# A change to a kernel

A Trainium2 kernel in Tile for eight cores. Each change is traced through the code before it is run; then its result is given, and at the end why.

## The inputs

From the reference program:

~~~python
kernel_name = 'mk_sandwich_d1_jaxref_r8_4fcaf9'
~~~

The reference program's inputs, by name, type and shape, before any split over the cores:

~~~text
L0_attn_x: bfloat16 [32, 256, 128]
L0_attn_in_proj_w: bfloat16 [128, 512]
L0_attn_conv_w: bfloat16 [256, 1, 3]
L0_attn_conv_b: bfloat16 [256]
L0_attn_x_proj_w: bfloat16 [256, 288]
L0_attn_dt_proj_w: bfloat16 [256, 256]
L0_attn_dt_proj_b: bfloat16 [256]
L0_attn_out_proj_w: bfloat16 [256, 128]
L0_attn_A_log: bfloat16 [256, 16]
L0_attn_D_param: bfloat16 [256]
L0_ffn_gate_w: bfloat16 [16, 128]
L0_ffn_Wg: bfloat16 [16, 256, 128]
L0_ffn_Wu: bfloat16 [16, 256, 128]
L0_ffn_Wd: bfloat16 [16, 128, 256]
L0_ffn_Ws_g: bfloat16 [256, 128]
L0_ffn_Ws_u: bfloat16 [256, 128]
L0_ffn_Ws_d: bfloat16 [128, 256]
~~~

## The kernel

This version passes the check below.

~~~python
import numpy as np
import ml_dtypes
from concourse import mybir
import concourse.bass as bass
A = mybir.AluOpType
F = mybir.ActivationFunctionType
X = mybir.AxisListType.X
BF = mybir.dt.bfloat16
F32 = mybir.dt.float32
U32 = mybir.dt.uint32
def input_shard_spec():
    return {"L0_attn_x": (("core_a", "core_b", "hbm"), None, None)}
def kernel(tc, ins, outs):
    nc = tc.nc
    out = outs[0]
    I = {k.replace("L0_attn_", "").replace("L0_ffn_", ""): v for k, v in ins.items()}
    bf = ml_dtypes.bfloat16
    eye = np.eye(128, dtype=np.float32)
    cb_np = np.zeros((128, 128 + 32), np.float32)
    cb_np[:, :128] = eye
    cb_np[:, 128:160] = np.arange(1, 33)[None, :]
    const_b = nc.inline_tensor(cb_np.astype(bf), name="const_b")
    cf_np = np.zeros((128, 128 + 8 + 4 + 4), np.float32)
    cf_np[:, 140:144] = -0.5
    cf_np[:, :128] = eye
    cf_np[:, 128:136] = (np.arange(128)[:, None] % 8 == np.arange(8)[None])
    cf_np[:, 136:140] = (np.arange(128)[:, None] // 32 == np.arange(4)[None])
    const_f = nc.inline_tensor(cf_np, name="const_f")
    with tc.sbuf_pool(name="w", bufs=1) as wp, \
            tc.sbuf_pool(name="a", bufs=2) as ap_, \
            tc.sbuf_pool(name="po", bufs=1) as po, \
            tc.sbuf_pool(name="sc", bufs=3) as sp, \
            tc.psum_pool(name="rep", bufs=2) as prep_, \
            tc.psum_pool(name="yp", bufs=1) as pyp, \
            tc.psum_pool(name="mi", bufs=3) as pm:
        V, S, G, T = nc.vector, nc.scalar, nc.gpsimd, nc.tensor
        xall = wp.tile([128, 8, 128], BF, name="xall")
        xv = I["x"].rearrange("b (p s) d -> p b (s d)", s=2)
        xw = xall[:].rearrange("p (b s) d -> p b (s d)", s=2)
        nc.sync.dma_start(out=xw[:, 0:2], in_=xv[:, 0:2])
        cw = wp.tile([128, 256, 3], BF, name="cw")
        nc.scalar.dma_start(out=cw[:].rearrange("p c k -> p (c k)"),
                          in_=I["conv_w"].rearrange("c o k -> o (c k)").to_broadcast([128, 768]))
        win = wp.tile([128, 512], BF, name="win")
        nc.scalar.dma_start(out=win[:], in_=I["in_proj_w"][:, :])
        alog = wp.tile([128, 2, 16], BF, name="alog")
        nc.sync.dma_start(out=alog[:], in_=I["A_log"].rearrange("(k p) n -> p k n", p=128))
        cb = wp.tile([128, 160], BF, name="cb")
        nc.sync.dma_start(out=cb[:], in_=const_b[:, :])
        cf = wp.tile([128, 144], F32, name="cf")
        nc.scalar.dma_start(out=cf[:], in_=const_f[:, :])
        wx = wp.tile([128, 2, 288], BF, name="wx")
        nc.sync.dma_start(out=wx[:], in_=I["x_proj_w"].rearrange("(k p) n -> p k n", p=128))
        wdt = wp.tile([128, 2, 256], BF, name="wdt")
        nc.sync.dma_start(out=wdt[:], in_=I["dt_proj_w"].rearrange("(k p) n -> p k n", p=128))
        cbr = wp.tile([1, 256], BF, name="cbr")
        nc.scalar.dma_start(out=cbr[:], in_=I["conv_b"].rearrange("(o c) -> o c", o=1))
        vecs = wp.tile([128, 2, 2], BF, name="vecs")
        with nc.allow_non_contiguous_dma(reason="tiny"):
            for i, k in enumerate(("dt_proj_b", "D_param")):
                nc.sync.dma_start(out=vecs[:, i, :], in_=I[k].rearrange("(k p) -> p k", p=128))
        wxT = wp.tile([128, 2, 256], BF, name="wxT")
        nc.sync.dma_start_transpose(out=wxT[:], in_=I["x_proj_w"][:, 0:256])
        nc.sync.dma_start(out=xw[:, 2:4], in_=xv[:, 2:4])
        wob = wp.tile([128, 8, 2, 128], BF, name="wob")
        G.memset(wob[:].rearrange("p a b c -> p (a b c)").bitcast(F32), 0.0)
        wgT = wp.tile([128, 16, 256], BF, name="wgT")
        wuT = wp.tile([128, 16, 256], BF, name="wuT")
        wdT = wp.tile([128, 2, 16, 128], BF, name="wdT")
        wsT = wp.tile([128, 2, 256], BF, name="wsT")
        wsd = wp.tile([128, 2, 128], BF, name="wsd")
        gwT = wp.tile([128, 16], BF, name="gwT")
        def small_loads():
            for j in range(4):
                nc.sync.dma_start(out=wob[32 * j:32 * j + 32, :, j % 2, :],
                                  in_=I["out_proj_w"].rearrange("(g e) m -> g e m", e=8))
            nc.sync.dma_start_transpose(out=gwT[:], in_=I["gate_w"][:, :])
            nc.sync.dma_start_transpose(out=wsT[:, 0, :], in_=I["Ws_g"][:, :])
            nc.sync.dma_start_transpose(out=wsT[:, 1, :], in_=I["Ws_u"][:, :])
            nc.sync.dma_start_transpose(out=wsd[:], in_=I["Ws_d"][:, :])
        def big_load(i, after):
            hf, e0 = i // 3, 8 * (i // 3)
            if i % 3 < 2:
                w_ = (wgT, wuT)[i % 3]
                S.copy(w_[0:1, e0, 0:1], after)
                nc.sync.dma_start_transpose(out=w_[:, e0:e0 + 8].rearrange("p e f -> p (e f)"),
                                            in_=I[("Wg", "Wu")[i % 3]][e0:e0 + 8].rearrange("e f d -> (e f) d"))
            else:
                for k in range(2):
                    S.copy(wdT[0:1, k, e0, 0:1], after)
                for k in range(2):
                    nc.sync.dma_start_transpose(
                        out=wdT[:, k, e0:e0 + 8].rearrange("p e m -> p (e m)"),
                        in_=I["Wd"][e0:e0 + 8].rearrange("e f d -> (e f) d")[:, 128 * k:128 * k + 128])
        idb = cb[:, 0:128]
        iota = cb[:, 128:160]
        idf = cf[:, 0:128]
        mask8 = cf[:, 128:136]
        mask4 = cf[:, 136:140]
        neghalf = cf[:, 140:144]
        blank = wp.tile([128, 512], BF, name="blank")
        V.memset(blank[:], 0.0)
        def spin(dst, n):
            for _ in range(n):
                T.matmul(dst, lhsT=blank[:, 0:128], rhs=blank[:], start=True, stop=True)
        ones = wp.tile([1, 512], BF, name="ones")
        G.memset(ones[:], 1.0)
        ones32 = wp.tile([32, 256], BF, name="ones32")
        G.memset(ones32[:], 1.0)
        NB, TC = 4, 64
        NT = 256 // TC
        das = [wp.tile([128, 8, 2, TC + 1], F32, name=f"da{i}") for i in range(NB)]
        bbs = [wp.tile([128, 8, 2, TC + 1], BF, name=f"bb{i}") for i in range(NB)]
        for i in range(NB):
            G.memset(das[i][:, :, :, 0:1], 0.0)
            G.memset(bbs[i][:, :, :, 0:1], 0.0)
        dscr = [[nc.dram_tensor(f"dscr{hb}{k}", [NT, 8, 16, 2 * TC], BF) for k in range(2)] for hb in range(2)]
        def ln_stats(srcs, n, eps=1e-5):
            st = ap_.tile([128, n, 6], F32, name="st", bufs=4)
            mv = ap_.tile([128, n, 2], F32, name="mv", bufs=4)
            for i, s_ in enumerate(srcs):
                V.bn_stats(out=st[:, i, :], in_=s_)
            for i in range(n):
                V.bn_aggr(out=mv[:, i, :], in_=st[:, i, :])
            rs = ap_.tile([128, n], F32, name="rs", bufs=4)
            V.tensor_scalar(rs[:], mv[:, :, 1], eps, None, A.add)
            G.tensor_tensor(rs[:], rs[:], neghalf[:, :n], A.pow)
            return mv, rs
        def nmr(mv, rs):
            nm = ap_.tile([128, 4], F32, name="nm", bufs=4)
            V.scalar_tensor_tensor(nm[:, :mv.shape[1]], mv[:, :, 0], -1.0, rs[:], A.mult, A.mult)
            return nm
        def norm(dst, src, mv, rs, i, nm=None):
            if nm is not None and i % 2:
                S.activation(dst, src, F.Identity, bias=nm[:, i:i + 1], scale=rs[:, i:i + 1])
            else:
                V.tensor_scalar(dst, src, mv[:, i, 0:1], rs[:, i:i + 1], A.subtract, A.mult)
        def ln1_stats(hb):
            Ds[hb]["ln1"] = ln_stats([xall[:, 4 * hb + j, :] for j in range(4)], 4)
        def ln1(hb):
            D = Ds[hb]
            mv, rs = D["ln1"]
            xn = ap_.tile([128, 4, 128], BF, name="xn")
            xnT = ap_.tile([128, 2, 258], BF, name="xnT")
            G.memset(xnT[:, :, 0:258:257], 0.0)
            ps = pm.tile([128, 4, 128], BF, name="m")
            nm = nmr(mv, rs) if hb else None
            for j in range(4):
                if hb:
                    S.activation(xn[:, j, :], xall[:, 4 + j, :], F.Identity, bias=nm[:, j:j + 1], scale=rs[:, j:j + 1])
                else:
                    norm(xn[:, j, :], xall[:, j, :], mv, rs, j)
                T.transpose(ps[:, j, :], xn[:, j, :], idb)
            S.copy(xnT[:, :, 1:257].rearrange("p b (t s) -> p b s t", s=2), ps[:].rearrange("p (b s) t -> p b s t", b=2))
            D["xnT"] = xnT
            yield
        Ds = [{}, {}]
        aneg = wp.tile([128, 2, 16], F32, name="aneg")
        winh = wp.tile([128, 512], BF, name="winh")
        wk = wp.tile([128, 3, 256], BF, name="wk")
        def prep_conv():
            V.tensor_scalar(aneg[:], alog[:], 75.0, None, A.min)
            S.activation(aneg[:], aneg[:], F.Exp)
            V.tensor_scalar(winh[:], win[:], 0.5, None, A.mult)
            for k in range(3):
                V.tensor_tensor(wk[:, k, :], winh[:, 0:256], cw[:, :, k], A.mult)
            V.tensor_scalar(cbr[:], cbr[:], 0.5, None, A.mult)
        def pre_a(hb, prep=None):
            D = Ds[hb]
            xnT = D["xnT"]
            u = D["u"] = ap_.tile([128, 2, 512], BF, name="u")
            us = []
            for m in range(2):
                ps = pm.tile([128, 512], F32, name="m")
                T.matmul(ps[:], lhsT=cbr[:, 128 * m:128 * m + 128], rhs=ones[:], start=True, stop=False)
                for k in range(3):
                    T.matmul(ps[:], lhsT=wk[:, k, 128 * m:128 * m + 128], rhs=xnT[:, :, k:k + 256],
                             start=False, stop=(k == 2))
                t_ = sp.tile([128, 512], BF, name="t_")
                S.activation(t_[:], ps[:], F.Tanh)
                us.append((t_, ps))
            yield
            if hb:
                yield
            for m in range(2):
                V.scalar_tensor_tensor(u[:, m, :], us[m][0][:], 1.0, us[m][1][:], A.add, A.mult)
            dt_ = D["dt"] = ap_.tile([128, 2, 512], BF, name="dt_")
            for m in range(2):
                ps = pm.tile([128, 512], F32, name="m")
                for k in range(2):
                    T.matmul(ps[:], lhsT=w2[:, k, 128 * m:128 * m + 128], rhs=u[:, k, :], start=(k == 0), stop=(k == 1))
                S.activation(dt_[:, m, :], ps[:], F.Softplus, bias=vf[:, 0, m:m + 1])
            yield
            if hb:
                yield
            bc = [D.setdefault("br", ap_.tile([128, 512], BF, name="br")), D.setdefault("cr", ap_.tile([128, 512], BF, name="cr"))]
            def bcr(s_):
                ps = pm.tile([128, 512], F32, name="m")
                for k in range(2):
                    T.matmul(ps[:], lhsT=wbr[:, k, s_].rearrange("p n e -> p (n e)"), rhs=u[:, k, :],
                             start=(k == 0), stop=(k == 1))
                (V.tensor_copy if hb == 0 else S.copy)(bc[s_][:], ps[:])
            dtu = D["dtu"] = ap_.tile([128, 2, NT, 2, TC], BF, name="dtu")
            for k in range(2):
                V.tensor_tensor(dtu[:, k].rearrange("p h b t -> p b h t"),
                                dt_[:, k, :].rearrange("p (b h t) -> p b h t", b=2, h=NT),
                                u[:, k, :].rearrange("p (b h t) -> p b h t", b=2, h=NT), A.mult)
            if prep:
                prep(0)
            bcr(0)
            if prep:
                prep(1)
            def keep(th):
                for k in range(2):
                    if (hb, th, k) != (0, 0, 0):
                        nc.sync.dma_start(out=dscr[hb][k][th].rearrange("e g t -> g e t"),
                                          in_=dtu[:, k, th].rearrange("p b t -> p (b t)"))
            D["keep"] = keep
            keep(0)
            yield
            bcr(1)
            if hb:
                for th in range(1, NT):
                    keep(th)
            yield
        def pre_g(hb):
            D = Ds[hb]
            gs = D["gs"] = ap_.tile([128, 8, 128], BF, name="gs")
            qs = []
            for q in range(2):
                ps = pm.tile([128, 4, 128], F32, name="m")
                for e in range(4):
                    for j in range(4):
                        T.matmul(ps[32 * j:32 * j + 32, e, :], lhsT=winh[:, 256 + 4 * q + e:512:8],
                                 rhs=D["xnT"][:, j // 2, 1 + j % 2:257 + j % 2:2],
                                 start=True, stop=True, tile_position=(0, 32 * j))
                t_ = sp.tile([128, 4, 128], BF, name="t_")
                S.activation(t_[:], ps[:], F.Tanh)
                qs.append((t_, ps))
            yield
            yield
            for q, (t_, ps) in enumerate(qs):
                V.scalar_tensor_tensor(gs[:, 4 * q:4 * q + 4, :], t_[:], 1.0, ps[:], A.add, A.mult)
        def pre_c(hb):
            D = Ds[hb]
            cbk = D["cbk"] = ap_.tile([128, 8, 512], BF, name="cbk")
            for e in range(8):
                S.activation(cbk[:, e, :], D["cr"][:], F.Copy, scale=mask8[:, e:e + 1])
                if e % 4 == 3:
                    yield
        last_b = [None]
        hh = {}
        def prep(n, part=None):
            hb, th, q = n // 16, n // 4 % 4, n % 4
            D = Ds[hb]
            if q == 0:
                hh[hb, th] = ap_.tile([128, 32, 2, TC + 1], BF, name="h")
            k, g0 = q // 2, 8 * (q % 2)
            da, b_ = das[n % NB], bbs[n % NB]
            def reps(sel, src):
                ps = prep_.tile([128, 8, 2, TC], F32, name="r")
                for i in range(8):
                    T.matmul(ps[:, i], lhsT=sel[:, g0 + i].rearrange("p n e -> p (n e)"), rhs=src, start=True, stop=True)
                return ps
            if part != 1:
                if q % 2 == 0:
                    ur = D["ur", k] = ap_.tile([128, 16, 2, TC], BF, name="urd", bufs=4)
                    if n != 0:
                        nc.sync.dma_start(out=ur[:].rearrange("p g b t -> p g (b t)"),
                                          in_=dscr[hb][k][th:th + 1].to_broadcast([16, 8, 16, 2 * TC]))
                if n < 2:
                    D["up"] = up = reps(selU, D["dtu"][:, k, th])
            if part == 0:
                return
            if n == 1:
                S.copy(D["ur", k][:, g0:g0 + 8], up[:])
            ps = reps(selA[:, k], D["dt"][:, k, :].rearrange("p (b h t) -> p b h t", b=2, h=NT)[:, :, th, :])
            S.activation(da[:, :, :, 1:TC + 1], ps[:], F.Exp)
            if n == 0:
                V.tensor_copy(D["ur", k][:, g0:g0 + 8], D["up"][:])
            urv = D["ur", k][:, g0:g0 + 8]
            brv = D["br"][:].rearrange("p (b h t) -> p b h t", b=2, h=NT)[:, None, :, th, :].to_broadcast([128, 8, 2, TC])
            if th > 0:
                S.copy(b_[:, :, :, 0:1], hh[hb, th - 1][:, 8 * q:8 * q + 8, :, TC:TC + 1])
            elif hb == 1:
                S.copy(b_[:, :, :, 0:1], blank[:, 0:16].rearrange("p (g b o) -> p g b o", b=2, o=1))
            if n in (16, 18, 20):
                D["late", n] = lambda: V.tensor_tensor(b_[:, :, :, 1:TC + 1], urv, brv, A.mult)
            else:
                last_b[0] = (V if n < 2 else G).tensor_tensor(b_[:, :, :, 1:TC + 1], urv, brv, A.mult)
        def run(n):
            hb, th, q = n // 16, n // 4 % 4, n % 4
            if ("late", n) in Ds[hb]:
                Ds[hb]["late", n]()
            V.tensor_tensor_scan(hh[hb, th][:, 8 * q:8 * q + 8].rearrange("p g b t -> p (g b t)"),
                                 das[n % NB][:].rearrange("p g b t -> p (g b t)"),
                                 bbs[n % NB][:].rearrange("p g b t -> p (g b t)"), 0.0, A.mult, A.add)
        vf = wp.tile([128, 2, 2], F32, name="vf")
        anb = wp.tile([128, 2, 16], BF, name="anb")
        idv = idb.rearrange("p (g e) -> p g e", e=8)
        selU = wp.tile([128, 16, 16, 8], BF, name="selU")
        selA = wp.tile([128, 2, 16, 16, 8], BF, name="selA")
        selD = wp.tile([128, 2, 8, 32], BF, name="selD")
        wbr = wp.tile([128, 2, 2, 16, 8], BF, name="wbr")
        w2 = wp.tile([128, 2, 256], BF, name="w2")
        G.memset(selD[:], 0.0)
        def prep_w():
            V.tensor_scalar(anb[:], aneg[:], -1.0, None, A.mult)
            G.tensor_copy(selU[:, 0:8], idv[:, 0:8, None, :].to_broadcast([128, 8, 16, 8]))
            for k in range(2):
                for g in range(0, 16, 8):
                    G.tensor_tensor(selA[:, k, g:g + 8], idv[:, g:g + 8, None, :].to_broadcast([128, 8, 16, 8]),
                                    anb[:, k, None, :, None].to_broadcast([128, 8, 16, 8]), A.mult)
                    if k == g == 0:
                        G.tensor_copy(selU[:, 8:16], idv[:, 8:16, None, :].to_broadcast([128, 8, 16, 8]))
            ps = pm.tile([128, 2, 256], F32, name="m")
            for m in range(2):
                for k in range(2):
                    T.matmul(ps[:, m, :], lhsT=wxT[:, k, 128 * m:128 * m + 128], rhs=wdt[:, k, :],
                             start=(k == 0), stop=(k == 1))
            V.tensor_copy(w2[:], ps[:])
            for k in range(2):
                V.tensor_copy(wbr[:, k], wx[:, k, 256:288].rearrange("p (s n) -> p s n", s=2)[:, :, :, None]
                              .to_broadcast([128, 2, 16, 8]))
            V.tensor_copy(vf[:], vecs[:])
            for k in range(2):
                V.tensor_scalar(selD[:, k, :, 16 * k:16 * k + 16], idb.rearrange("p (g e) -> p e g", e=8),
                                vf[:, 1, k:k + 1], None, A.mult)
        def contract(hb, th):
            D, h = Ds[hb], hh[hb, th]
            cbk, u = D["cbk"], D["u"]
            R = TC // 2
            if th == 0:
                D["gy"] = po.tile([128, 8, NT, R], BF, name="gy")
            y = pyp.tile([128, R, 8], F32, name="y")
            for e in range(8):
                for k in range(2):
                    for j in range(4):
                        c = 256 * (j // 2) + TC * th + j % 2
                        T.matmul(y[32 * j:32 * j + 32, :, e], lhsT=selD[:, k, e, :],
                                 rhs=u[:, k, c:c + TC - 1:2], start=(e == 0 and k == 0), stop=False,
                                 tile_position=(0, 32 * j), skip_group_check=True)
            if (hb, th) == (1, 3):
                yield
            for r in range(R):
                if r == R // 2:
                    yield
                for j in range(4):
                    b, t = j // 2, 2 * r + j % 2
                    T.matmul(y[32 * j:32 * j + 32, r, :], lhsT=h[:, :, b, 1 + t],
                             rhs=cbk[:, :, 256 * b + TC * th + t], start=False, stop=True,
                             tile_position=(0, 32 * j), skip_group_check=True)
            yield
            yield
            V.tensor_tensor(D["gy"][:, :, th, :], y[:].rearrange("p t e -> p e t"),
                            D["gs"][:, :, R * th:R * th + R], A.mult)
        def post(hb):
            D = Ds[hb]
            def PS(shape, dt=F32, big=False):
                return prep_.tile(shape, dt, name="r") if hb and big else pm.tile(shape, dt, name="m")
            def PT(name, shape, dt=BF, bufs=2):
                return po.tile(shape, dt, name=name, bufs=bufs)
            gy = D["gy"]
            if hb:
                os_ = [prep_.tile([128, 2, 512], F32, name="r") for _ in range(2)]
                oj = [os_[j // 2][:, j % 2, 0:128] for j in range(4)]
                for e in range(8):
                    for j in range(4):
                        T.matmul(oj[j], lhsT=gy[32 * j:32 * j + 32, e].rearrange("p h t -> p (h t)"),
                                 rhs=wob[32 * j:32 * j + 32, e, j % 2, :], start=(e == 0), stop=(e == 7),
                                 tile_position=(32 * j, 0))
            else:
                os_ = [pm.tile([128, 2, 128], F32, name="m") for _ in range(2)]
                oj = [os_[j // 2][:, j % 2, :] for j in range(4)]
                for e in range(8):
                    for i in range(2):
                        T.matmul(os_[i][:].rearrange("p j m -> p (j m)"),
                                 lhsT=gy[64 * i:64 * i + 64, e].rearrange("p h t -> p (h t)"),
                                 rhs=wob[64 * i:64 * i + 64, e].rearrange("p j m -> p (j m)"),
                                 start=(e == 0), stop=(e == 7), tile_position=(64 * i, 0))
            yield
            yield
            groups = ((0, 1), (2, 3)) if hb else ((0, 1, 2, 3),)
            x1 = PT("x1", [128, 4, 128], F32)
            xm = PT("xm", [128, 4, 128], F32)
            xn = PT("xn2", [128, 4, 128])
            xT = PT("xT2", [128, 4, 128])
            ps = PS([128, 4, 128], BF)
            st1 = [ln_stats([oj[j] for j in gr], len(gr)) for gr in groups]
            yield
            st2 = []
            for gr, (mv, rs) in zip(groups, st1):
                nm = nmr(mv, rs)
                for i, j in enumerate(gr):
                    if i % 2 == 0:
                        V.tensor_scalar(xm[:, j, :], xall[:, 4 * hb + j, :], nm[:, i:i + 1], None, A.add)
                    else:
                        S.activation(xm[:, j, :], xall[:, 4 * hb + j, :], F.Identity, bias=nm[:, i:i + 1])
                for i, j in enumerate(gr):
                    V.scalar_tensor_tensor(x1[:, j, :], oj[j], rs[:, i:i + 1], xm[:, j, :], A.mult, A.add)
                st2.append(ln_stats([x1[:, j, :] for j in gr], len(gr)))
            yield
            for gr, (mv, rs) in zip(groups, st2):
                nm = nmr(mv, rs)
                for i, j in enumerate(gr):
                    if hb:
                        norm(xn[:, j, :], x1[:, j, :], mv, rs, i, nm)
                    else:
                        S.activation(xn[:, j, :], x1[:, j, :], F.Identity, bias=nm[:, i:i + 1], scale=rs[:, i:i + 1])
                for j in gr[::2] + gr[1::2]:
                    T.transpose(ps[:, j, :], xn[:, j, :], idb)
            S.copy(xT[:], ps[:])
            lg = PS([128, 4, 16])
            for j in range(4):
                T.matmul(lg[:, j, :], lhsT=xT[:, j, :], rhs=gwT[:], start=True, stop=True)
            yield
            yield
            mx = PT("mx", [128, 4], F32)
            V.tensor_reduce(mx[:], lg[:], axis=X, op=A.max)
            sc = PT("sc", [128, 4, 16], F32)
            V.tensor_tensor(sc[:], lg[:], mx[:, :, None].to_broadcast([128, 4, 16]), A.subtract)
            S.activation(sc[:], sc[:], F.Exp)
            hsh = PT("hsh", [128, 2, 512])
            sh = []
            def shared():
                for f in range(2):
                    pg = PS([128, 512], F32, True)
                    pu = PS([128, 512])
                    for i, p_ in ((0, pg), (1, pu)):
                        T.matmul(p_[:], lhsT=wsT[:, i, 128 * f:128 * f + 128], rhs=xT[:].rearrange("p j t -> p (j t)"),
                                 start=True, stop=True)
                    ge = sp.tile([128, 512], BF, name="ge")
                    up = sp.tile([128, 512], BF, name="t_")
                    S.activation(ge[:], pg[:], F.Gelu)
                    S.copy(up[:], pu[:])
                    sh.append((ge, up))
                if hb:
                    shared2()
            def shared2():
                for f, (ge, up) in enumerate(sh):
                    (G if hb else V).tensor_tensor(hsh[:, f, :], ge[:], up[:], A.mult)
            yield
            sm = PT("sm", [128, 4], F32)
            V.tensor_reduce(sm[:], sc[:], axis=X, op=A.add)
            V.reciprocal(sm[:], sm[:])
            scr = PT("scr", [128, 2, 2, 16], F32)
            V.tensor_tensor(scr[:].rearrange("p s b e -> p b s e"), sc[:].rearrange("p (b s) e -> p b s e", b=2),
                            sm[:].rearrange("p (b s) -> p b s", b=2)[:, :, :, None].to_broadcast([128, 2, 2, 16]), A.mult)
            cur = PS([32, 128, 2])
            for s_ in range(2):
                T.transpose(cur[:, :, s_], scr[:, s_].rearrange("p b e -> p (b e)"), idf)
            cur = cur[:].rearrange("p t s -> p (t s)")
            scb = PT("scb", [128, 2, 2, 16])
            S.copy(scb[:], scr[:])
            if hb:
                yield
                shared()
            yield
            for r in range(4):
                m8 = PT("m8", [32, 8], F32)
                V.max(m8[:], cur)
                nx = PT("tk", [32, 256], F32)
                V.match_replace(nx[:], m8[:], cur, -1.0)
                cur = nx[:]
            pick = PT("tk", [32, 256], F32)
            V.tensor_scalar(pick[:], cur, 0.0, None, A.is_lt)
            pos = PT("tk", [32, 256], F32)
            V.tensor_tensor_scan(pos[:], ones32[:], pick[:], 0.0, A.mult, A.add)
            slot = PT("slot", [32, 256], BF)
            V.tensor_tensor(slot[:], pos[:], pick[:], A.mult)
            ps = PS([128, 2, 2, 16], BF)
            for s_ in range(2):
                T.transpose(ps[:, s_].rearrange("p b e -> p (b e)"), slot[:, s_:256:2], idb[:32, :32])
            yield
            slt = PT("slt", [128, 2, 2, 16])
            V.tensor_copy(slt[:], ps[:])
            P = PT("P", [128, 2, 2, 16, 32], bufs=1)
            xg = PT("xg", [128, 16, 2, 32], bufs=1)
            pt = PT("pt", [128, 8, 2, 128], bufs=1)
            gps = []
            def turn(b):
                ps = PS([128, 4, 2, 128], BF, True)
                for eg in range(4):
                    for s_ in range(2):
                        T.transpose(ps[:, eg, s_, :], P[:, b, s_, 4 * eg:4 * eg + 4].rearrange("p e c -> p (e c)"), idb)
                return ps
            tps = []
            for b in range(2):
                V.tensor_tensor(P[:, b], slt[:, :, b, :, None].to_broadcast([128, 2, 16, 32]),
                                iota[:, None, None, :].to_broadcast([128, 2, 16, 32]), A.is_equal)
                ps = PS([128, 512])
                for s_ in range(2):
                    T.matmul(ps[:], lhsT=xn[:, 2 * b + s_, :], rhs=P[:, b, s_].rearrange("p e c -> p (e c)"),
                             start=(s_ == 0), stop=(s_ == 1))
                gps.append(ps)
            if hb:
                tps.append(turn(0))
                yield
            for b in range(2):
                (S.copy if b == 0 or not hb else V.tensor_copy)(xg[:, :, b, :], gps[b][:].rearrange("p (e c) -> p e c", c=32))
            fo = pyp.tile([128, 4, 128], F32, name="y") if hb else None
            if not hb:
                shared()
                yield
            def fo_shared():
                for j in range(4):
                    for f in range(2):
                        T.matmul(fo[:, j, :], lhsT=hsh[:, f, 128 * j:128 * j + 128], rhs=wsd[:, f, :],
                                 start=(f == 0 and j == 0), stop=False, skip_group_check=True)
            wps = [None]
            def weigh():
                wps = PS([128, 8, 4])
                for b in range(2):
                    for eg in range(4):
                        for s_ in range(2):
                            T.matmul(wps[:, 4 * b + eg, :], lhsT=P[:, b, s_, 4 * eg:4 * eg + 4].rearrange("p e c -> p (e c)"),
                                     rhs=scb[:, s_, b, 4 * eg:4 * eg + 4], start=(s_ == 0), stop=(s_ == 1))
                wm = PT("wm", [128, 8, 4], F32)
                V.tensor_tensor(wm[:], wps[:], mask4[:, None, :].to_broadcast([128, 8, 4]), A.mult)
                iw = PT("iw", [128, 8], F32)
                V.tensor_reduce(iw[:], wm[:], axis=X, op=A.add)
                return iw
            hs = PT("hs", [128, 16, 2, 64], bufs=1)
            gu = {}
            def stage(eg):
                pg = PS([128, 4, 2, 64], F32, True) if eg < 3 or hb else prep_.tile([128, 4, 2, 64], F32, name="r")
                pu = PS([128, 4, 2, 64]) if eg < 3 or hb else prep_.tile([128, 4, 2, 64], F32, name="r")
                for w_, p_ in ((wgT, pg), (wuT, pu)):
                    for e4 in range(4):
                        for f in range(2):
                            T.matmul(p_[:, e4, f, :], lhsT=w_[:, 4 * eg + e4, 128 * f:128 * f + 128],
                                     rhs=xg[:, 4 * eg + e4].rearrange("p b c -> p (b c)"), start=True, stop=True)
                ge = sp.tile([128, 4, 2, 64], BF, name="ge")
                S.activation(ge[:], pg[:], F.Gelu)
                gu[eg] = ge, pu
            def mulhs(eg):
                ge, pu = gu[eg]
                V.tensor_tensor(hs[:, 4 * eg:4 * eg + 4], ge[:], pu[:], A.mult)
            if hb:
                yield
                stage(0)
                S.copy(pt[:, 0:4], tps[0][:])
                mulhs(0)
                stage(1)
                mulhs(1)
                stage(2)
                S.copy(pt[:, 4:8], turn(1)[:])
                iw = weigh()
                fo_shared()
                mulhs(2)
                stage(3)
                mulhs(3)
            else:
                stage(0)
                S.copy(pt[:, 0:4], turn(0)[:])
                yield
                shared2()
                mulhs(0)
                yield
                stage(1)
                yield
                mulhs(1)
                stage(2)
                stage(3)
                S.activation(PT("warm", [128, 1], F32)[:], blank[:, 0:1], F.Exp)
                yield
                mulhs(2)
                S.copy(pt[:, 4:8], turn(1)[:])
                yield
                mulhs(3)
                iw = weigh()
            eo = PT("eo", [128, 8, 128], bufs=1)
            eps = [PS([128, 4, 128]) for b in range(2)]
            for eg in range(4):
                for b in range(2):
                    for f in range(2):
                        for e4 in range(4):
                            T.matmul(eps[b][32 * e4:32 * e4 + 32, eg, :], lhsT=hs[:, 4 * eg + e4, f, 32 * b:32 * b + 32],
                                     rhs=wdT[:, f, 4 * eg + e4, :], start=(f == 0), stop=(f == 1),
                                     tile_position=(0, 32 * e4), skip_group_check=True)
            yield
            for b in range(2):
                if hb and b:
                    for eg in range(4):
                        if eg < 3:
                            S.activation(eo[:, 4 + eg, :], eps[b][:, eg, :], F.Copy, scale=iw[:, 4 + eg:5 + eg])
                        else:
                            V.tensor_scalar(eo[:, 4 + eg, :], eps[b][:, eg, :], iw[:, 4 + eg:5 + eg], None, A.mult)
                elif hb:
                    V.tensor_tensor(eo[:, 4 * b:4 * b + 4, :], eps[b][:],
                                    iw[:, 4 * b:4 * b + 4, None].to_broadcast([128, 4, 128]), A.mult)
                else:
                    for eg in range(4):
                        S.activation(eo[:, 4 * b + eg, :], eps[b][:, eg, :], F.Copy, scale=iw[:, 4 * b + eg:4 * b + eg + 1])
            if not hb:
                yield
                fo = PS([128, 4, 128])
                fo_shared()
            for j in range(4):
                for eg in range(4):
                    T.matmul(fo[:, j, :], lhsT=pt[:, 4 * (j // 2) + eg, j % 2, :],
                             rhs=eo[:, 4 * (j // 2) + eg, :], start=False, stop=(eg == 3), skip_group_check=True)
            yield
            st3 = [ln_stats([fo[:, j, :] for j in gr], len(gr)) for gr in groups]
            yield
            mine = D["mine"] = PT("mine", [128, 4, 128])
            xm = PT("xm", [128, 4, 128], F32)
            for gr, (mv, rs) in zip(groups, st3):
                nm = nmr(mv, rs)
                for i, j in enumerate(gr):
                    if i % 2 == 0:
                        S.activation(xm[:, j, :], x1[:, j, :], F.Identity, bias=nm[:, i:i + 1])
                    else:
                        V.tensor_scalar(xm[:, j, :], x1[:, j, :], nm[:, i:i + 1], None, A.add)
                for i, j in (list(enumerate(gr))[1::2] + list(enumerate(gr))[::2]):
                    V.scalar_tensor_tensor(mine[:, j, :], fo[:, j, :], rs[:, i:i + 1], xm[:, j, :], A.mult, A.add)
        def send(hb, mine):
            every = [ap_.tile([128, 8, 256], BF, name="urd", bufs=4) for b in range(2)]
            ov = out.rearrange("(r b) (p s) d -> p r b (s d)", r=8, s=2)
            with tc.collective(replica_groups=[list(range(8))], shared_outs=[e_[:] for e_ in every], sems=2) as cc:
                for b in range(2):
                    cc.remote_dma_broadcast_einops(every[b][:], mine[:, 2 * b:2 * b + 2].rearrange("p j m -> p (j m)"),
                                                   remote_sem=cc.sems[b], repeat="R p f -> S p R f")
                for b in range(2):
                    cc.wait_inc(cc.sems[b], 16, acquire=[every[b][:]])
            for b in range(2):
                (nc.scalar if b and hb else nc.sync).dma_start(out=ov[:, :, 2 * hb + b], in_=every[b][:])
        def go(*gens):
            for g_ in gens:
                for _ in g_:
                    pass
        def chain(*fs):
            for f_ in fs:
                g_ = f_()
                if g_ is not None:
                    yield from g_
        def cc(hb, th):
            return lambda: contract(hb, th)
        EN = {mybir.EngineType.DVE, mybir.EngineType.PE, mybir.EngineType.Activation}
        with tc.manual_schedule(engines=EN):
            spin(pm.tile([128, 512], F32, name="m")[:], 15)
            ln1_stats(0)
            prep_conv()
            go(ln1(0))
            prep_w()
            pa = pre_a(0, lambda p=0: prep(0, p))
            next(pa), next(pa)
            ln1_stats(1)
            next(pa)
            def go_on():
                go(pa)
            run(0)
            prep(1)
            go_on()
            prep(2)
            prep(3)
            for th in range(1, NT):
                Ds[0]["keep"](th)
            prep(4)
            side = {}
            def at(n, g_):
                side.setdefault(n, []).append(g_)
            at(0, pre_c(0))
            at(1, chain(small_loads))
            at(2, pre_g(0))
            at(4, contract(0, 0))
            at(3, ln1(1))
            for i, n in enumerate((4, 5, 6, 18, 19, 20)):
                at(n, chain(lambda i=i, n=n: big_load(i, Ds[n // 16]["cr"][0:1, i:i + 1])))
            at(6, pre_a(1))
            at(8, contract(0, 1))
            at(12, contract(0, 2))
            at(12, pre_g(1))
            at(13, pre_c(1))
            p0 = chain(cc(0, 3), lambda: post(0))
            at(15, p0)
            at(20, contract(1, 0))
            at(24, contract(1, 1))
            at(27, contract(1, 2))
            B = chain(cc(1, 3), lambda: post(1))
            live = []
            FREEZE = 29
            for n in range(32):
                if n:
                    run(n)
                if n and n + NB < 32:
                    prep(n + NB)
                live += side.pop(n, [])
                if n == 31:
                    next(B)
                live = [g_ for g_ in live if (g_ is p0 and n >= FREEZE) or next(g_, live) is not live]
            tc.hold_ready_signals([list(range(8))], last_b[0].ins)
            live = [g_ for g_ in live if g_ is not p0]
            go(*live)
            for c in "BBBABABBBABABBBAABBABABASBBBB":
                if c == "S":
                    send(0, Ds[0]["mine"])
                else:
                    next(B if c == "B" else p0, None)
            go(p0, B)
            send(1, Ds[1]["mine"])
~~~

## The check

Each version is built for the chip and then run in the instruction-level simulator with its race detector on. The run must end, and the outputs must be finite and agree with the reference within bounds. A version can fail by a data race, a semaphore race, a deadlock, NaN or inf, wrong values, a read of memory that it has not written, or a refusal by the build. The simulator fills memory that was never written with NaN and refuses most reads of bytes that still belong to an earlier tile. Tile gives a tile its slot at its first write; tiles of one tag take their slots in the order in which the code first writes them, while other ready work may be reordered; a deadlock over slots is found when the kernel is built. The race detector takes semaphore waits and drains, with what follows from them, as order. Queue order serves between TensorE's matmuls and transposes, except in the row-tile case below; on another engine it does not order a compute instruction's write after an earlier compute instruction's read, whatever the distance. It also counts as data races, when nothing orders them, two engines on one PSUM bank and 32-partition quadrant, reads included; two matmuls from different row tiles of one tiling mode into one bank and quadrant; and two Pool instructions in which different Q7 cores both read or both write the same 16 partitions, the cores being counted from each operand's start partition. A wait on an engine's compute instruction covers its earlier compute instructions. Most reads of SBUF or PSUM bytes last written under another tensor's name are refused, padding included.

## Change 1, to the kernel above

~~~diff
--- before.py
+++ after.py
@@ -70,7 +70,9 @@
         wsT = wp.tile([128, 2, 256], BF, name="wsT")
         wsd = wp.tile([128, 2, 128], BF, name="wsd")
         gwT = wp.tile([128, 16], BF, name="gwT")
+        iota2 = wp.tile([128, 32, 16], BF, name="iota2")
         def small_loads():
+            G.tensor_copy(iota2[:], iota[:, :, None].to_broadcast([128, 32, 16]))
             for j in range(4):
                 nc.sync.dma_start(out=wob[32 * j:32 * j + 32, :, j % 2, :],
                                   in_=I["out_proj_w"].rearrange("(g e) m -> g e m", e=8))
@@ -351,7 +353,8 @@
                              rhs=cbk[:, :, 256 * b + TC * th + t], start=False, stop=True,
                              tile_position=(0, 32 * j), skip_group_check=True)
             yield
-            yield
+            if (hb, th) != (1, 1):
+                yield
             V.tensor_tensor(D["gy"][:, :, th, :], y[:].rearrange("p t e -> p e t"),
                             D["gs"][:, :, R * th:R * th + R], A.mult)
         def post(hb):
@@ -474,7 +477,7 @@
             yield
             slt = PT("slt", [128, 2, 2, 16])
             V.tensor_copy(slt[:], ps[:])
-            P = PT("P", [128, 2, 2, 16, 32], bufs=1)
+            P = PT("P", [128, 2, 2, 32, 16], bufs=1)
             xg = PT("xg", [128, 16, 2, 32], bufs=1)
             pt = PT("pt", [128, 8, 2, 128], bufs=1)
             gps = []
@@ -482,22 +485,22 @@
                 ps = PS([128, 4, 2, 128], BF, True)
                 for eg in range(4):
                     for s_ in range(2):
-                        T.transpose(ps[:, eg, s_, :], P[:, b, s_, 4 * eg:4 * eg + 4].rearrange("p e c -> p (e c)"), idb)
+                        T.transpose(ps[:, eg, s_, :], P[:, b, s_, :, 4 * eg:4 * eg + 4].rearrange("p c e -> p e c"), idb)
                 return ps
             tps = []
             for b in range(2):
-                V.tensor_tensor(P[:, b], slt[:, :, b, :, None].to_broadcast([128, 2, 16, 32]),
-                                iota[:, None, None, :].to_broadcast([128, 2, 16, 32]), A.is_equal)
+                V.tensor_tensor(P[:, b], slt[:, :, b, None, :].to_broadcast([128, 2, 32, 16]),
+                                iota2[:, None].to_broadcast([128, 2, 32, 16]), A.is_equal)
                 ps = PS([128, 512])
                 for s_ in range(2):
-                    T.matmul(ps[:], lhsT=xn[:, 2 * b + s_, :], rhs=P[:, b, s_].rearrange("p e c -> p (e c)"),
+                    T.matmul(ps[:], lhsT=xn[:, 2 * b + s_, :], rhs=P[:, b, s_].rearrange("p c e -> p (c e)"),
                              start=(s_ == 0), stop=(s_ == 1))
                 gps.append(ps)
             if hb:
                 tps.append(turn(0))
                 yield
             for b in range(2):
-                (S.copy if b == 0 or not hb else V.tensor_copy)(xg[:, :, b, :], gps[b][:].rearrange("p (e c) -> p e c", c=32))
+                (S.copy if b == 0 or not hb else V.tensor_copy)(xg[:, :, b, :], gps[b][:].rearrange("p (c e) -> p e c", c=32))
             fo = pyp.tile([128, 4, 128], F32, name="y") if hb else None
             if not hb:
                 shared()
@@ -513,7 +516,7 @@
                 for b in range(2):
                     for eg in range(4):
                         for s_ in range(2):
-                            T.matmul(wps[:, 4 * b + eg, :], lhsT=P[:, b, s_, 4 * eg:4 * eg + 4].rearrange("p e c -> p (e c)"),
+                            T.matmul(wps[:, 4 * b + eg, :], lhsT=P[:, b, s_, :, 4 * eg:4 * eg + 4].rearrange("p c e -> p e c"),
                                      rhs=scb[:, s_, b, 4 * eg:4 * eg + 4], start=(s_ == 0), stop=(s_ == 1))
                 wm = PT("wm", [128, 8, 4], F32)
                 V.tensor_tensor(wm[:], wps[:], mask4[:, None, :].to_broadcast([128, 8, 4]), A.mult)
@@ -565,9 +568,9 @@
                 S.activation(PT("warm", [128, 1], F32)[:], blank[:, 0:1], F.Exp)
                 yield
                 mulhs(2)
+                yield
+                mulhs(3)
                 S.copy(pt[:, 4:8], turn(1)[:])
-                yield
-                mulhs(3)
                 iw = weigh()
             eo = PT("eo", [128, 8, 128], bufs=1)
             eps = [PS([128, 4, 128]) for b in range(2)]
@@ -676,7 +679,6 @@
             at(15, p0)
             at(20, contract(1, 0))
             at(24, contract(1, 1))
-            at(27, contract(1, 2))
             B = chain(cc(1, 3), lambda: post(1))
             live = []
             FREEZE = 29
@@ -686,6 +688,10 @@
                 if n and n + NB < 32:
                     prep(n + NB)
                 live += side.pop(n, [])
+                if n == 27:
+                    y2 = contract(1, 2)
+                    next(y2), next(y2)
+                    live.append(y2)
                 if n == 31:
                     next(B)
                 live = [g_ for g_ in live if (g_ is p0 and n >= FREEZE) or next(g_, live) is not live]
~~~

### Trace

**Step 1. The hunks in order.**
- `iota2`: new tile in `wp`, [128, 32, 16] bf16, 1024 B per partition. It is written by Pool in `small_loads` (trip n=1).
- `contract`: the last bare `yield` is skipped for (1, 1), which touches the timing of tag `y` (`yp`, bufs=1).
- `P`: layout changes from [b, s, e, c] to [b, s, c, e], same bytes.
- `turn`, the build of `P`, the gather matmul, the `xg` copy and `weigh`: new index orders.
- `post(0)`: `mulhs(3)` now precedes `S.copy(pt[:, 4:8], turn(1)[:])`, and that copy moves past a `yield`. Tags `m` and `r`.
- Driver: `at(27, contract(1, 2))` becomes an inline `y2` advanced twice, then appended to `live`.

**Step 2. Does the extra 1024 B fit?** Each tile is rounded to 32 B.
- `wp` before: 85216. This includes `wgT`/`wuT`/`wdT` 24576, `das` 16640, `bbs` 8320, `selA` 8192, `selU` 4096 and `wob` 4096.
- `ap_`: 74816 (`h` 16640, `cbk` 16384, `urd` 16384, five pairs of 4096 or 2112, the rest small).
- `sp`: 6144.
- `po`: 42048.

The sum is 208224 B, and 209248 B with `iota2`. The Trainium skill's SBUF page gives about 208 KiB usable, which is 212992 B. About 3.7 KB stay free. Any storage the collective takes is not printed.

**Step 3. Who writes `iota2` before it is read?** The write is `G.tensor_copy(iota2[:], iota[:, :, None].to_broadcast([128, 32, 16]))`. Its source is `cb[:, 128:160]`, loaded by DMA from `const_b`. Both operands are in SBUF and start at partition 0, so Pool may run it and each core stays on its own 16 partitions. `chain(small_loads)` runs the function at n=1; it returns None and the generator ends. The first reader is the `is_equal` of `post(0)`. All 32x16 elements are written under that name, and the Pool-to-DVE dependency goes through Tile's tracking. Values 1 to 32 are exact in bf16. This is settled.

**Step 4. Do the shapes of the new `P` agree?** `slt[:, :, b, None, :]` is [128, 2, 1, 16], broadcast over c to [128, 2, 32, 16]. `iota2[:, None]` is [128, 1, 32, 16], broadcast over s. So P[p, b, s, c, e] = (slt[s, b, e] == c+1), which is the old P with c and e exchanged. Both inputs and the output have three free dims.

The gather matmul takes `P[:, b, s_]` as 512 contiguous elements ordered c·16+e. The evacuation reads `"p (c e) -> p e c", c=32`, giving [128, 16, 32] for `xg[:, :, b, :]`. For e=5, c=3 it reads column 53, where the matmul wrote c=3, e=5. The middle case agrees, as do column 0 and column 511 (c=31, e=15).

**Step 5. Do the stationary operands keep the order (e c)?** `P[:, b, s_, :, 4 * eg:4 * eg + 4].rearrange("p c e -> p e c")` is [128, 4, 32] with steps 1 and 16. Output partition 32·e4+c then holds expert 4·eg+e4, slot c. That is what `mask4` (partition // 32) and the write `eps[b][32 * e4:32 * e4 + 32, eg, :]` expect, so `pt`, `iw` and `eo` stay aligned.

Is a two-free-dim stationary operand legal? Dim 0 steps one row, and the later dims are element steps inside it. The SBUF page describes an operand as a start address with up to four step/count pairs, so the hardware form holds it: 4·32 = 128 columns, partition start 0. The passing code merges these dims into one before each such call, so no printed line shows the builder taking three-dim weights. Moving operands such as `xnT[:, :, k:k+256]` do go in that way. The Trainium skill does not say whether the builder's transpose checks rank. The residue is a builder check, not a hardware rule. The bf16 transpose output `ps[:, eg, s_, :]` is 128 unit-step elements, an even run on a 4-byte boundary.

**Step 6. Does `y` (one slot) stay in order?** `contract(1, 1)` starts at n=24 and reaches its r=16 yield. At n=25 it reaches the yield after the loop. At n=26 it issues the `gy` multiply and ends.

`y2` at n=27: the first `next` issues the selD matmuls and r=0..15. The second issues r=16..31. The pass over `live` in the same trip takes the conditional yield, and n=28 multiplies. The slot's previous reader is the n=26 multiply, which is earlier on DVE. `contract(1, 3)` first writes `y` at n=31, after n=28.

Is `h[1, 2]` whole? Chunks n=24..27 fill it, and `run(27)` precedes the inline block in trip 27. PE therefore waits on an earlier DVE instruction. `run(28)` writes `h[1, 3]` into the slot of `h[1, 1]`, whose matmuls were issued by n=25. `cbk` and `gs` of half 1 date from trips 12 to about 15. No cycle arises.

**Step 7. Slots of `m` and `r` after the moved `turn(1)`.** In program order a tag is safe if live tiles never exceed its bufs. `post(0)` reaches `stage(0)`/`turn(0)` at n=28 and freezes at 29. The string then gives: A1 `mulhs(0)`, A2 `stage(1)`, A3 (after 7 B) `mulhs(1)`, stages 2 and 3, A4 `mulhs(2)`, A5 (after 11 B) `mulhs(3)`, turn, weigh, `eps`.

For B, B4 to B7 hold both `r` slots as `os_`. A3's stage 3 comes after B7, and its `pu` holds one `r` until A5; B12's `pg` is later. On `m`: B8 leaves `lg`, freed at B10, and B11 leaves `cur`. At A5 there are `cur` and the turn tile, which its own copy frees; then `wps`, freed by `wm`; then two `eps` beside `cur`. That makes exactly three of three. The turn tile is released before `eps`, and A6 releases both `eps` before B12's `pu`.

Could strict rotation of slots put `eps[0]` on `cur`? Slots come from a free pool. The rotation suspicion fails.

**Step 8. Single-buffered tiles in `po` across the halves.** `P` of half 0 is last read by `turn(1)` and `weigh` at A5. Half 1 writes `P` at B14, after A7. `pt` of half 0 is last written at A5 and read at A7, and half 1 writes it only after S. `hs[:, 12:16]` is complete before the `eps` matmuls, since `mulhs(3)` comes first. A9 sets `mine` just before S.

**Step 9. Weighing.** No fault was found. The riskiest new access is the stationary read of `P` with steps 1 and 16. It is closed for values by `mask4` and the `eps` partition order, and for form by the four-pair operand layout; only an unseen rank check could refuse it. The tightest schedule point, three `m` tiles at A5, holds. The forecast is a pass.

Verdict before the run: it passes the check (chance of passing: 85 in 100).

### Result

The version was refused by the build.

~~~text
AssertionError: matmul: the stationary operand (lhsT) lowers to [[2048, 128], [1, 4], [16, 32]], which must be a [K, M] pattern with exactly one free dimension (got 3 dims including the partition dim); slice or rearrange lhsT so its free dims merge (the compiler back end: "RHS AP can only have one free dimension")
~~~

## Trying a fix

Step 5 left open a builder check on the rank of a stationary operand; that check refused. `P` has rows of 2·2·32·16 = 2048 elements, and `P[:, b, s_, :, 4 * eg:4 * eg + 4].rearrange("p c e -> p e c")` walks four experts at step 1, then 32 slots at step 16. Since 16·32 is not 1, the dims cannot merge. `turn` and `weigh` both pass this operand; `turn(0)` comes first in the code, but the message names neither. This repair is to give 128 columns in order (e4 c) at one step, because `mask4` and `eps` want partition 32·e4+c. Placing the expert group innermost, at (32·e4+c)·4+eg, gives step 4. `slt`, `iota2` and the `xg` copy must follow it; an innermost unit step for both `is_equal` inputs is kept.

~~~diff
--- before.py
+++ after.py
@@ -71,7 +71,7 @@
         wsd = wp.tile([128, 2, 128], BF, name="wsd")
         gwT = wp.tile([128, 16], BF, name="gwT")
-        iota2 = wp.tile([128, 32, 16], BF, name="iota2")
+        iota2 = wp.tile([128, 32, 4], BF, name="iota2")
         def small_loads():
-            G.tensor_copy(iota2[:], iota[:, :, None].to_broadcast([128, 32, 16]))
+            G.tensor_copy(iota2[:], iota[:, :, None].to_broadcast([128, 32, 4]))
             for j in range(4):
                 nc.sync.dma_start(out=wob[32 * j:32 * j + 32, :, j % 2, :],
@@ -476,7 +476,9 @@
                 T.transpose(ps[:, s_].rearrange("p b e -> p (b e)"), slot[:, s_:256:2], idb[:32, :32])
             yield
-            slt = PT("slt", [128, 2, 2, 16])
-            V.tensor_copy(slt[:], ps[:])
-            P = PT("P", [128, 2, 2, 32, 16], bufs=1)
+            slt = PT("slt", [128, 2, 8, 4])
+            for b in range(2):
+                V.tensor_copy(slt[:, b].rearrange("p (s f) g -> p s f g", s=2),
+                              ps[:, :, b, :].rearrange("p s (g f) -> p s f g", f=4))
+            P = PT("P", [128, 2, 2, 128, 4], bufs=1)
             xg = PT("xg", [128, 16, 2, 32], bufs=1)
             pt = PT("pt", [128, 8, 2, 128], bufs=1)
@@ -486,13 +488,14 @@
                 for eg in range(4):
                     for s_ in range(2):
-                        T.transpose(ps[:, eg, s_, :], P[:, b, s_, :, 4 * eg:4 * eg + 4].rearrange("p c e -> p e c"), idb)
+                        T.transpose(ps[:, eg, s_, :], P[:, b, s_, :, eg], idb)
                 return ps
             tps = []
             for b in range(2):
-                V.tensor_tensor(P[:, b], slt[:, :, b, None, :].to_broadcast([128, 2, 32, 16]),
-                                iota2[:, None].to_broadcast([128, 2, 32, 16]), A.is_equal)
+                V.tensor_tensor(P[:, b].rearrange("p s (f c) g -> p (s f) c g", f=4),
+                                slt[:, b, :, None, :].to_broadcast([128, 8, 32, 4]),
+                                iota2[:, None, :, :].to_broadcast([128, 8, 32, 4]), A.is_equal)
                 ps = PS([128, 512])
                 for s_ in range(2):
-                    T.matmul(ps[:], lhsT=xn[:, 2 * b + s_, :], rhs=P[:, b, s_].rearrange("p c e -> p (c e)"),
+                    T.matmul(ps[:], lhsT=xn[:, 2 * b + s_, :], rhs=P[:, b, s_].rearrange("p r g -> p (r g)"),
                              start=(s_ == 0), stop=(s_ == 1))
                 gps.append(ps)
@@ -501,5 +504,7 @@
                 yield
             for b in range(2):
-                (S.copy if b == 0 or not hb else V.tensor_copy)(xg[:, :, b, :], gps[b][:].rearrange("p (c e) -> p e c", c=32))
+                (S.copy if b == 0 or not hb else V.tensor_copy)(
+                    xg[:, :, b, :].rearrange("p (g f) c -> p g f c", f=4),
+                    gps[b][:].rearrange("p (f c g) -> p g f c", f=4, g=4))
             fo = pyp.tile([128, 4, 128], F32, name="y") if hb else None
             if not hb:
@@ -517,5 +522,5 @@
                     for eg in range(4):
                         for s_ in range(2):
-                            T.matmul(wps[:, 4 * b + eg, :], lhsT=P[:, b, s_, :, 4 * eg:4 * eg + 4].rearrange("p c e -> p e c"),
+                            T.matmul(wps[:, 4 * b + eg, :], lhsT=P[:, b, s_, :, eg],
                                      rhs=scb[:, s_, b, 4 * eg:4 * eg + 4], start=(s_ == 0), stop=(s_ == 1))
                 wm = PT("wm", [128, 8, 4], F32)
~~~

Both stationary reads become one free dim of 128 at step 4, and strided operands such as `winh[:, 256 + 4 * q + e:512:8]` already build. Column 32·f+c of group g is expert 4·g+f, slot c, so `scb`, `wdT` and `eo` stay as they are. Every rearranged operand has at most three free dims. `iota2` shrinks to 256 B. The risks are a slip in the new index orders and a schedule fault that the build's early refusal hid. Chance of passing: 84 in 100.

The patched version passed the check.

The pass confirms that one free dimension at step 4 is accepted for both reads of `P`, and that the schedule hunks hold beside it; it was not run on a chip. The patch cures the fault for the check. It gives up runs of 16 in the comparison, now runs of 4, and adds a second copy into `slt`. No single hunk was tested alone.

## Why change 1 failed

The deciding rule comes from the builder's message: a stationary operand has exactly one free dimension after merging. Two dims with counts above 1 merge only when the outer step equals the inner count times the inner step. Before the change, expert stepped 32 over 32 contiguous slots, so `"p e c -> p (e c)"` gave 128 elements at step 1. That order of `P` protected both `turn` and `weigh`.

On a chip. The build refuses this version, so no program exists and nothing reaches a chip.

The trace in hindsight. Step 5 derived the right pattern, "[128, 4, 32] with steps 1 and 16", and asked whether it is legal. It then leaned on the SBUF page's general four-pair layout and on `xnT[:, :, k:k+256]`, which is a moving operand and proves nothing about weights. In "The residue is a builder check, not a hardware rule" the first half came true; the second was asserted without support, and the message quotes the compiler back end.

The printed code gave the hint. The stationary operands are single strided runs, as `winh[:, 256 + 4 * q + e:512:8]` and `h[:, :, b, 1 + t]`, or are merged by a rearrange, as in `selA`, `wbr`, `gy` and the old `P`. Step 5 noticed the merging and did not treat it as a requirement.

Step 9 named the right access as riskiest but called it closed, leaving open only "an unseen rank check", which is what refused it. The sums of step 2 and the index orders of steps 4 and 5 hold. The failing version stopped in the build, so its schedule was not run; the patched version keeps the schedule hunks of steps 6 to 8 and passed.

To carry over. When a change reorders a tile's free dims, recompute the step and count of every slice used as `lhsT` or as a transpose's input, and check that its free dims merge into one. A moving operand with several free dims is no evidence for the stationary one.
